# Per-head query loads for blocks 1 and 2 shared between the sync and GpSimd DMA queues, with a reordered mask in the first blocks

A Trainium2 kernel in raw Bass, reviewed for correctness before it was run.

## The reference

~~~python
import numpy as np
import jax
import jax.numpy as jnp
def _softmax(x, axis=-1):
    return jax.nn.softmax(x, axis=axis)
def _gelu(x):
    return jax.nn.gelu(x, approximate=True)
def _silu(x):
    return jax.nn.silu(x)
def _sigmoid(x):
    return jax.nn.sigmoid(x)
def _layernorm(x, axis=-1, eps=1e-05):
    m = jnp.mean(x, axis=axis, keepdims=True)
    v = jnp.var(x, axis=axis, keepdims=True)
    return (x - m) / jnp.sqrt(v + eps)
def _scatter_add(tgt, idx, src, axis=0):
    return tgt.at[idx].add(src)
def _segment_sum(src, seg, n):
    return jax.ops.segment_sum(src, seg, n)
kernel_name = 'mk_seq_postln_d1_jaxref_r8_310f0e'
def setup_inputs(seed: int=0):
    np.random.seed(seed)
    _w = jnp.asarray
    def _L0_attn_setup():
        import jax, jax.numpy as jnp
        import numpy as np
        EMBED_DIM = 128
        NUM_HEADS = 16
        HEAD_DIM = EMBED_DIM // NUM_HEADS
        BATCH = 2
        SEQ = 256
        BASE = 10000.0
        EPS = 1e-05
        def _lrpe(t, theta, offset=0):
            n = t.shape[-2]
            idx = (jnp.arange(n) + offset).reshape(1, -1, 1).astype(theta.dtype)
            ang = theta * idx
            return jnp.concatenate([t * jnp.cos(ang), t * jnp.sin(ang)], axis=-1)
        key = jax.random.key(seed)
        ks = jax.random.split(key, 8)
        d, h, hd = (EMBED_DIM, NUM_HEADS, HEAD_DIM)
        s = d ** (-0.5)
        x = jax.random.normal(ks[0], (BATCH, SEQ, d), dtype=jnp.float32)
        Wq = jax.random.normal(ks[1], (d, d), dtype=jnp.float32) * s
        Wk = jax.random.normal(ks[2], (d, d), dtype=jnp.float32) * s
        Wv = jax.random.normal(ks[3], (d, d), dtype=jnp.float32) * s
        Wo = jax.random.normal(ks[4], (d, d), dtype=jnp.float32) * s
        G1 = jax.random.normal(ks[5], (d, hd), dtype=jnp.float32) * s
        G2 = jax.random.normal(ks[6], (hd, d), dtype=jnp.float32) * hd ** (-0.5)
        gamma = jnp.ones((d,), jnp.float32)
        beta = jnp.zeros((d,), jnp.float32)
        theta = jnp.asarray((BASE ** (-2.0 / (h * hd) * np.arange(h * hd))).reshape(h, 1, hd), dtype=jnp.float32)
        return {'x': x, 'Wq': Wq, 'Wk': Wk, 'Wv': Wv, 'Wo': Wo, 'G1': G1, 'G2': G2, 'gamma': gamma, 'beta': beta, 'theta': theta}
    _L0_attn_in = _L0_attn_setup()
    def _L0_ffn_setup():
        import jax, jax.numpy as jnp
        import numpy as np
        B, S, H = (4, 256, 128)
        E, K = (8, 2)
        I_R, I_S = (4 * H, 8 * H)
        CAP_FACTOR = 1.25
        SCALE = 1.0
        key = jax.random.key(seed)
        ks = jax.random.split(key, 9)
        std = 0.02
        return {'x': jax.random.normal(ks[0], (B, S, H), jnp.float32), 'router_w': std * jax.random.normal(ks[1], (E, H), jnp.float32), 'rg': std * jax.random.normal(ks[2], (E, H, I_R), jnp.float32), 'ru': std * jax.random.normal(ks[3], (E, H, I_R), jnp.float32), 'rd': std * jax.random.normal(ks[4], (E, I_R, H), jnp.float32), 'sg': std * jax.random.normal(ks[5], (H, I_S), jnp.float32), 'su': std * jax.random.normal(ks[6], (H, I_S), jnp.float32), 'sd': std * jax.random.normal(ks[7], (I_S, H), jnp.float32)}
    _L0_ffn_in = _L0_ffn_setup()
    _d = {'L0_attn_x': _L0_attn_in['x'], 'L0_attn_Wq': _L0_attn_in['Wq'], 'L0_attn_Wk': _L0_attn_in['Wk'], 'L0_attn_Wv': _L0_attn_in['Wv'], 'L0_attn_Wo': _L0_attn_in['Wo'], 'L0_attn_G1': _L0_attn_in['G1'], 'L0_attn_G2': _L0_attn_in['G2'], 'L0_attn_gamma': _L0_attn_in['gamma'], 'L0_attn_beta': _L0_attn_in['beta'], 'L0_attn_theta': _L0_attn_in['theta'], 'L0_ffn_router_w': _L0_ffn_in['router_w'], 'L0_ffn_rg': _L0_ffn_in['rg'], 'L0_ffn_ru': _L0_ffn_in['ru'], 'L0_ffn_rd': _L0_ffn_in['rd'], 'L0_ffn_sg': _L0_ffn_in['sg'], 'L0_ffn_su': _L0_ffn_in['su'], 'L0_ffn_sd': _L0_ffn_in['sd']}
    _x0 = _d['L0_attn_x']
    _d['L0_attn_x'] = jax.random.normal(jax.random.fold_in(jax.random.key(seed), 1), (16, 512, 128), dtype=_x0.dtype)
    del _x0
    return _d
def reference(L0_attn_x, L0_attn_Wq, L0_attn_Wk, L0_attn_Wv, L0_attn_Wo, L0_attn_G1, L0_attn_G2, L0_attn_gamma, L0_attn_beta, L0_attn_theta, L0_ffn_router_w, L0_ffn_rg, L0_ffn_ru, L0_ffn_rd, L0_ffn_sg, L0_ffn_su, L0_ffn_sd):
    def _L0_attn_ref(x, Wq, Wk, Wv, Wo, G1, G2, gamma, beta, theta):
        import jax, jax.numpy as jnp
        import numpy as np
        EMBED_DIM = 128
        NUM_HEADS = 16
        HEAD_DIM = EMBED_DIM // NUM_HEADS
        BATCH = 2
        SEQ = 256
        BASE = 10000.0
        EPS = 1e-05
        def _lrpe(t, theta, offset=0):
            n = t.shape[-2]
            idx = (jnp.arange(n) + offset).reshape(1, -1, 1).astype(theta.dtype)
            ang = theta * idx
            return jnp.concatenate([t * jnp.cos(ang), t * jnp.sin(ang)], axis=-1)
        b, n, d = x.shape
        h, hd = (NUM_HEADS, HEAD_DIM)
        q = jax.nn.silu(x @ Wq)
        k = jax.nn.silu(x @ Wk)
        v = x @ Wv
        split = lambda t: t.reshape(b, n, h, hd).transpose(0, 2, 1, 3)
        q, k, v = (split(q), split(k), split(v))
        q = _lrpe(q, theta)
        k = _lrpe(k, theta)
        mask = jnp.tril(jnp.ones((n, n), dtype=x.dtype))
        energy = jnp.einsum('bhnd,bhmd->bhnm', q, k) * mask
        out = jnp.einsum('bhnm,bhmd->bhnd', energy, v)
        out = out.transpose(0, 2, 1, 3).reshape(b, n, d)
        out = out @ Wo
        gate = jax.nn.sigmoid(x @ G1 @ G2)
        out = out * gate
        mu = jnp.mean(out, axis=-1, keepdims=True)
        var = jnp.var(out, axis=-1, keepdims=True)
        out = (out - mu) / jnp.sqrt(var + EPS) * gamma + beta
        return out
    def _L0_ffn_ref(x, router_w, rg, ru, rd, sg, su, sd):
        import jax, jax.numpy as jnp
        import numpy as np
        B, S, H = (4, 256, 128)
        E, K = (8, 2)
        I_R, I_S = (4 * H, 8 * H)
        CAP_FACTOR = 1.25
        SCALE = 1.0
        b, s, h = x.shape
        T = b * s
        capacity = max(int(CAP_FACTOR * T / E), 1)
        xf = x.reshape(T, h)
        eps = jnp.finfo(x.dtype).eps
        xn = xf * jax.lax.rsqrt(jnp.mean(xf * xf, axis=-1, keepdims=True) + eps)
        logits = xn @ router_w.T
        probs = jax.nn.softmax(logits, axis=-1)
        topk_p, topk_i = jax.lax.top_k(probs, K)
        rw = topk_p / jnp.sum(topk_p, axis=-1, keepdims=True)
        one_hot = jax.nn.one_hot(topk_i, E, dtype=x.dtype)
        mask = one_hot.sum(1)
        wdense = (one_hot * rw[..., None]).sum(1)
        sel = mask.T.astype(bool)
        order = jnp.argsort(~sel, axis=1, stable=True)
        dispatch = order[:, :capacity]
        count = sel.sum(axis=1)
        valid = (jnp.arange(capacity)[None, :] < count[:, None]).astype(x.dtype)
        xg = xf[dispatch]
        gate = jax.nn.silu(jnp.einsum('ech,ehi->eci', xg, rg))
        up = jnp.einsum('ech,ehi->eci', xg, ru)
        eout = jnp.einsum('eci,eih->ech', gate * up, rd)
        w = jnp.take_along_axis(wdense.T, dispatch, axis=1)
        contrib = eout * (w * valid)[..., None]
        routed = jnp.zeros_like(xf).at[dispatch.reshape(-1)].add(contrib.reshape(-1, h))
        shared = jax.nn.silu(x @ sg) * (x @ su) @ sd
        return shared + SCALE * routed.reshape(b, s, h)
    x = L0_attn_x
    x = _layernorm(x + _L0_attn_ref(x, L0_attn_Wq, L0_attn_Wk, L0_attn_Wv, L0_attn_Wo, L0_attn_G1, L0_attn_G2, L0_attn_gamma, L0_attn_beta, L0_attn_theta), axis=-1)
    x = _layernorm(x + _L0_ffn_ref(x, L0_ffn_router_w, L0_ffn_rg, L0_ffn_ru, L0_ffn_rd, L0_ffn_sg, L0_ffn_su, L0_ffn_sd), axis=-1)
    return x
_drawn_inputs = setup_inputs
def setup_inputs(seed=0):
    import zlib
    import numpy as np
    out = dict(_drawn_inputs(seed))
    spreads = {'L0_attn_gamma': (1.0, 0.2), 'L0_attn_beta': (0.0, 0.1)}
    factors = {'L0_ffn_router_w': 8.0,
     'L0_ffn_rg': 8.0,
     'L0_ffn_ru': 8.0,
     'L0_ffn_rd': 8.0,
     'L0_ffn_sg': 3.431,
     'L0_ffn_su': 3.402,
     'L0_ffn_sd': 3.403}
    for name, (base, spread) in spreads.items():
        noise = np.random.default_rng([zlib.crc32(name.encode()), seed]).standard_normal(out[name].shape)
        drawn = base * np.exp(spread * noise) if base else spread * noise
        out[name] = jnp.asarray(drawn.astype(out[name].dtype))
    for name, factor in factors.items():
        out[name] = (out[name] * factor).astype(out[name].dtype)
    return out
~~~

## The kernel before

This version passed the check below.

Parts that the change does not touch are left out, as marked.

~~~python
import concourse.bass as bass
from concourse import mybir
from contextlib import ExitStack
f32 = mybir.dt.float32
f32r = mybir.dt.float32r
bf16 = mybir.dt.bfloat16
i32 = mybir.dt.int32
u32 = mybir.dt.uint32
ALU = mybir.AluOpType
ACT = mybir.ActivationFunctionType
AX = mybir.AxisListType
P = 128
D = 128
B, S = 16, 512
NC = S // P
T = 64
NS = S // T - 1
H, HD = 16, 8
E, FR, FS = 8, 512, 1024
CAP = int(1.25 * B * S / E)
SLOTS = E * CAP
RW = D + 3
NT = B * S
NOWHERE = 4.0 * NT
CT = CAP // P
LATE = 3
NB = 6
DIRECT = 10
EARLY = B - LATE
GROUPS = [(0, 4), (4, 4), (8, 2)]
EPS = 1e-5
EPS_RMS = 2.0 ** -23
FAR = 16384.0
TWO_PI = [6.28125, 0.0019350051879882812, 3.01991598e-07]
MAGIC = 12582912.0
PI_IN = 3.1415925
def build(nc, x, wqk, wvg, g1t, g2, wo, gamma, beta, theta, rwt, rg, ru, rd, sg, su, sd, out):
# ... lines 38 to 40 left out
    with ctx:
        def sb(name, shape, dt=f32):
            return ctx.enter_context(nc.sbuf_tensor(name, shape, dt))
        def sem(name):
            return ctx.enter_context(nc.semaphore(name))
        xg_d = nc.dram_tensor("dispatched_rows", [SLOTS, RW], f32, kind="Internal").ap()
        sum_d = nc.dram_tensor("summed_rows", [NT, D], f32, kind="Internal").ap()
        sum_b = sum_d.rearrange("(b p c) d -> b p (c d)", b=B, p=P)
        x1_d = nc.dram_tensor("x1_rows", [LATE, P, NC * D], f32, kind="Internal").ap()
# ... lines 50 to 65 left out
        COARSE, FINE = S // 32, 32
        PARTS = 2 * (COARSE + FINE)
# ... lines 68 to 82 left out
        QT = sb("QT", [P, 2, 2, 2, 2 * P])
        KT = sb("KT", [P, 2, 2, S])
        q_space = sb("QM", [P, 8 * S])
        QM = q_space[:, 0:4 * S].rearrange("p (g h t c n) -> p g h t c n", g=2, t=2, c=2, h=2)
        Kt = sb("Kt", [P, 2, NC, 256])
        VP = sb("VP", [P, 2, NC, 512])
        EM = sb("EM", [P, 2, 2, 8, T])
        SM = sb("SM", [P, NS, 128])
# ... lines 91 to 134 left out
        SF = 5
# ... lines 136 to 143 left out
        with nc.sbuf_tensor("hidden_rounded", [P, FS // P, S], f32r) as place:
# ... lines 145 to 159 left out
        EB2 = ctx.enter_context(nc.psum_tensor("energy_banks", [P, 2, 512], f32))
        EG2 = ctx.enter_context(nc.psum_tensor("energy_and_gate_banks", [P, 2, 512], f32))
        banks = [ctx.enter_context(nc.psum_tensor(f"bank{i}", [P, 512], f32)) for i in range(4)]
        PB, OB, SBK, GB, UB = banks[0:2], EG2[:, 0], banks[2], EG2[:, 1], banks[3]
        AV2 = EB2[:, :, 4 * T:8 * T]
        EB = [EB2[:, 0], EB2[:, 1], GB, UB]
# ... lines 166 to 171 left out
        pe_kt = sem("k_by_token")
        pe_E = sem("energies")
        pe_S = sem("state_summed")
        pe_av = sem("attention_out")
# ... lines 176 to 186 left out
        a_kt = sem("kt_ready"); a_out = sem("out_copied"); a_x1T = sem("x1T_ready"); a_tw = sem("route_tanh")
        v_xlo = sem("xlo_ready"); v_qk = sem("qk_turned"); v_mask = sem("energies_masked"); v_S = sem("state_masked")
        v_y = sem("gated"); v_bn = sem("stats"); v_ag = sem("moments"); v_lm = sem("means_negated"); v_ve = sem("variance_eps"); v_ln = sem("ln_steps")
        v_x1 = sem("x1_ready"); v_lg = sem("logits_copied"); v_rt = sem("route_steps"); v_M = sem("choices_ready")
# ... lines 191 to 194 left out
        g_fill = sem("dispatch_table_filled"); g_sc = (sem("rows_dispatched_even"), sem("rows_dispatched_odd"))
        g_q0 = (sem("first_q_by_head_first"), sem("first_q_by_head_second")); g_qm = (sem("q_by_head_first"), sem("q_by_head_second"))
        sp_x1 = sem("sums_stored"); xs_free = sem("sums_kept")
        e_ld = sem("expert_weights_loaded"); e_ldx = sem("expert_rows_loaded"); e_xT = sem("e_transposed"); e_gt = sem("e_gate"); e_gu = sem("e_up"); e_dn = sem("e_down")
        e_hi = sem("e_xhi"); e_lo = sem("e_xlo"); e_silu = sem("e_silu"); e_h = sem("e_hidden"); e_y = sem("e_copied")
        e_w = sem("e_weights_split"); s_ld = sem("shared_loaded"); sd_ld = sem("shared_down_loaded_again"); s_w = sem("shared_split")
        e_ix = sem("e_goal_steps"); e_goal = sem("e_goals")
        e_sc = (sem("e_scattered_even"), sem("e_scattered_odd"))
        m_ld = [sem(f"m_loaded{i}") for i in range(NB)]; m_st = [sem(f"m_stored{i}") for i in range(NB)]
        m_x1 = (sem("x1_loaded_even"), sem("x1_loaded_odd")); m_x1T = sem("m_x1_transposed"); m_a = sem("m_x1T_ready"); m_half = sem("m_last_half_down"); m_sum = sem("m_last_sum"); m_o2 = sem("m_last_rows")
        pe_again = sem("rows_turned_again")
        m_s = sem("m_shift"); sp_x1b = sem("x1_stored")
        m_bn = sem("m_stats"); m_ag = sem("m_moments"); m_ve = sem("m_variance_eps"); m_r = sem("m_rstd"); m_o = sem("m_normed")
        def need(eng, s, value):
            if value > 0:
                eng.wait_ge(s, value)
        def last(n):
            return min(n, B - 1)
        def within(b, lo, hi):
            return lo <= b <= hi
        def stage1(eng, step, blocks=range(-1, B)):
            for b in blocks:
                step(b, b % 2)
        def shared_turn(b):
            if 2 <= b < DIRECT + 2:
                return b - 2
            return None
        def spare_turn(b, k):
            return 2 * (b - DIRECT - 2) + k
        def dispatches(n):
            return P * (n // 2) if n > 1 else 0
        def loads_of_q(b):
            return P * b + P // 2 if b >= 0 else 0
        def q_by_head(eng, par, g2, h, loaded):
            rows = slice(16 * h, 16 * h + 16)
            eng.dma_start(QM[rows, g2, h % 2].rearrange("p t c n -> p (t c n)"),
                          QT[rows, par, g2].rearrange("p t n -> p (t n)")).then_inc(loaded, 16)
        products = KT[:, 0].rearrange("p i (a b) -> p i a b", b=FINE)
        coarse = [sines[:, i, 0:2 * COARSE].rearrange("p (t a) -> p t a", t=2).unsqueeze(3).broadcast_to([P, 2, COARSE, FINE])
                  for i in (0, 1)]
        fine = [sines[:, i, 2 * COARSE:PARTS].rearrange("p (t b) -> p t b", t=2).unsqueeze(2).broadcast_to([P, 2, COARSE, FINE])
                for i in (0, 1)]
        def down_T(q):
            return sf[:, (8 * q + 7) % SF]
        def gates_before(b, c):
            q = shared_turn(b)
            if q is not None:
                return 8 * q + (0, 1, 3, 6)[c]
            if not no_ffn(b):
                return 0
            return 8 * SPARE + spare_turn(b, 0) + ((0, 0, 1, 2) if b == DIRECT + 2 else (1, 2, 2, 2) if b == B - 1 else (1, 1, 2, 2))[c]
        def masks_before_spare(b, k):
            if b == DIRECT + 2:
                return 8 * b + (3, 5)[k]
            return 8 * b + ((-1, 1) if b == B - 1 else (-1, 3))[k]
        def normed_by_act(b):
            return shared_turn(b) is not None
        def normed_before(b):
            return min(max(b - 2, 0), DIRECT)
        def by_copy(w):
            return w.rearrange("p (h d t) -> p h t d", t=2, d=HD)
# ... lines 256 to 273 left out
        SPARE, RELOADED, AGAIN = DIRECT, DIRECT + 1, DIRECT + 2
        def rows_stored(b):
            return sum(16 if k < DIRECT + 4 else 32 for k in range(DIRECT + 2, b + 1) if k != B)
        EARLY_SUMS = [m for m in range(B) if m not in [late(i) for i in range(LATE)]]
        JOBS = [[(m, False) for m in EARLY_SUMS[0:3]]]
# ... lines 279 to 281 left out
        FIRST_JOB = [sum(len(x) for x in JOBS[:g]) for g in range(LATE + 1)]
        ALL_JOBS = [j for x in JOBS for j in x]
        block = ctx.enter_context(nc.Block())
        @block.sync
        def _(sp):
# ... lines 287 to 289 left out
            sp.dma_start(sq[:, 0], wqk).then_inc(ld_q, 16)
            for dst, src in [(g1t_s, g1t), (g2_s, g2), (wvg_s[:, 0:D], wvg)]:
                sp.dma_start(dst, src).then_inc(ld_g, 16)
            for dst, src in [(bet[:], beta.rearrange("(o d) -> o d", o=1).broadcast_to([P, D])), (wo_s[:], wo), (rwt_s[:], rwt),
# ... lines 294 to 302 left out
            def load_weights(e, par):
                sp.dma_start(wraw[:, par, 0], rg[e]).then_inc(e_ld, 16)
                sp.dma_start(wraw[:, par, 1], ru[e]).then_inc(e_ld, 16)
                sp.dma_start(wd[:, par], rd[e].rearrange("(f p) d -> p f d", p=P)).then_inc(e_ld, 16)
            def load_rows(e, par):
                sp.dma_start(xg[:, par], xg_r[e]).then_inc(e_ldx, 16)
            xg_r = xg_d.rearrange("(e p j) d -> e p j d", e=E, p=P)
            def step(b, par):
                if within(b, 0, 13):
                    need(sp, ld_x, 16 * (b + 2))
                    need(sp, pe_xT, b + 1)
                    need(sp, g_xb, b + 1)
                    sp.dma_start(xin[:, par], x_v[b + 2]).then_inc(ld_x, 16)
                if no_ffn(b) or b == B + 1:
                    need(sp, v_x1, 4 * (b - 1))
                    sp.dma_start(sum_b[b - 2].rearrange("p (c d) -> p c d", c=NC), x1[:, par, :, 0:D]).then_inc(sp_x1b, 16)
                    if b < DIRECT + 4:
                        sp.wait_ge(sp_x1b, rows_stored(b))
                        sp.dma_start(x1t[:, par].rearrange("p c d -> p (c d)"), sum_b[b - 2]).then_inc(m_x1[par], 16)
                    else:
                        n = [late(i) for i in range(LATE)].index(b - 2)
                        sp.dma_start(x1_d[n].rearrange("p (c d) -> p c d", c=NC), x1[:, par, :, 0:D]).then_inc(sp_x1b, 16)
                        sp.wait_ge(sp_x1b, rows_stored(b))
                def double(f, fp, i):
                    need(sp, a_silu, 4 * f + 2 * i + 2)
                    need(sp, pe_av, 4 * (f - 1))
                    need(sp, pe_E, 8 * (f - 1))
                    need(sp, pe_kt, 2 * (f - 2) + 2)
                    need(sp, g_qm[0], loads_of_q(f - 2))
                    need(sp, g_qm[1], loads_of_q(f - 2))
                    for g2 in (0, 1):
                        rows = sq[P // 2 * g2:P // 2 * (g2 + 1), i]
                        for t2 in (0, 1):
                            if i == 0:
                                sp.dma_start(QT[t2::2, fp, :, g2], rows.rearrange("p (t n) -> p t n", t=2)).then_inc(once_ld[0], 16)
                            else:
                                sp.dma_start(KT[t2::2, fp, g2], rows).then_inc(once_ld[1], 16)
                def keep_sum(q, m):
                    need(sp, v_xs, q + 1)
                    sp.dma_start(sum_b[m], xs[:, q % 2].rearrange("p c d -> p (c d)")).then_inc(sp_x1, 16)
                    need(sp, sp_x1, 16 * (q + 1))
                    sp.sem_inc(xs_free, 1)
                if projected_once(b + 1):
                    double(b + 1, 1 - par, 0)
                if shared_turn(b - 1) is not None:
                    keep_sum(shared_turn(b - 1), shared_turn(b - 1))
                if projected_once(b + 1):
                    double(b + 1, 1 - par, 1)
                if within(b, -1, 14):
                    if b == -1:
                        sp.wait_ge(z_qm, 1)
                    need(sp, v_qk, 4 * b + 6)
                    for g2 in (0, 1):
                        need(sp, pe_E, 8 * b + 4 * g2 + 4)
                        for h in range(4 if b == -1 else 8):
                            q_by_head(sp, 1 - par, g2, h, g_qm[g2])
                if b == B:
                    sp.wait_ge(pe_av, 4 * B)
                    sp.dma_start(sd_s, sd.rearrange("(f p) d -> p f d", p=P)).then_inc(sd_ld, 16)
                    load_weights(0, 0)
                    keep_sum(SPARE, DIRECT)
                if b == B + 1:
                    keep_sum(RELOADED, DIRECT + 1)
                    for n in (B, B + 1):
                        sp.wait_ge(g_sc[n % 2], dispatches(n))
                    load_rows(0, 0)
                    sp.wait_ge(e_ldx, 16)
                    load_rows(1, 1)
                    keep_sum(AGAIN, B - 2)
            stage1(sp, step, range(-1, B + 2))
            def step(e, par):
                if within(e, 0, E - 2):
                    need(sp, e_ld, 48 * (e + 1))
                    need(sp, e_w, 4 * e)
                    need(sp, e_dn, 3 * e)
                    load_weights(e + 1, 1 - par)
                if within(e, 0, E - 3):
                    need(sp, e_ldx, 16 * (e + 2))
                    need(sp, e_xT, 3 * (e + 1))
                    need(sp, e_goal, e + 1)
                    load_rows(e + 2, par)
            stage2(sp, step)
            def load_x1(n):
# ... lines 386 to 413 left out
        def _(gp):
# ... lines 415 to 469 left out
            gp.wait_ge(z_qm, 1)
            gp.wait_ge(v_qk, 2)
            for g2 in (0, 1):
                for h in range(4, 8):
                    q_by_head(gp, 0, g2, h, g_q0[g2])
            xg_r = xg_d.rearrange("(e p j) d -> e p (j d)", e=E, p=P)
            gp.wait_ge(ld_w, 4 * 16)
            def step(b, par):
# ... lines 478 to 480 left out
                    g.tensor_tensor(rs[:], ve[:], minus_half[:, 0:NC], ALU.pow).then_inc(g_r1, 1)
                    if normed_by_act(n):
                        need(gp, g_r1, n)
                        g.tensor_tensor(centred1[:], less_mean[:], rs[:], ALU.mult).then_inc(g_c1, 1)
                def split_shared(i):
                    hi, lo = (ws_hi[:, i], ws_lo[:, i]) if i < 2 else (flat(sd_hi), flat(sd_lo))
                    g.tensor_copy(hi, sraw[i]).then_inc(s_w, 1)
                    gp.wait_ge(s_w, 2 * i + 1)
                    g.tensor_tensor(lo, sraw[i], hi.bitcast(f32), ALU.subtract).then_inc(s_w, 1)
                def input_and_bias(n):
                    need(gp, ld_x, 16 * (n + 1))
                    need(gp, v_ln, 8 * (n - 1))
                    g.tensor_tensor(xb[:, n % 2], xin[:, n % 2], bet[:].unsqueeze(1).broadcast_to([P, NC, D]),
                                    ALU.add).then_inc(g_xb, 1)
                def dispatch(n, js):
                    need(gp, g_fill, P)
                    need(gp, v_slot, n - 1)
                    need(gp, v_e0, n - 1)
                    need(gp, v_tok, n - 1)
                    need(gp, a_tw, n - 1)
                    for j in js:
                        if n == B - 1 and j == 4:
                            first_rstd(B)
                        g.indirect_dma_start(out=xg_d, out_offset=bass.IndirectOffsetOnAxis(ap=slot[:, n % 2, j:j + 1], axis=0),
                                             in_=x1[:, n % 2, j % NC, :], in_offset=None, bounds_check=SLOTS - 1,
                                             oob_is_err=False).then_inc(g_sc[n % 2], 16)
                def fill(e):
                    gp.dma_start(xg_r[e], empty[:]).then_inc(g_fill, 16)
                if b in (1, 2):
                    gp.wait_ge(c_pool, 25)
                    gp.wait_ge(g_qm[1], loads_of_q(b))
                    need(gp, pe_E, 8 * b + 2)
                    fill(4 * b - 4)
                    if b == 1:
                        split_shared(2)
                    need(gp, pe_av, 4 * b + 1)
                    fill(4 * b - 3)
                    first_rstd(b)
                    need(gp, pe_av, 4 * b + 2)
                    fill(4 * b - 2)
                    need(gp, pe_av, 4 * b + 3)
                    fill(4 * b - 1)
                if 3 <= b < DIRECT + 2:
                    q = shared_turn(b)
                    need(gp, pe_av, 4 * b + 1)
                    dispatch(b - 1, (0,))
                    need(gp, pe_S, NS * b + 4)
                    dispatch(b - 1, (1,))
                    need(gp, pe_av, 4 * b + 2)
                    dispatch(b - 1, (2,))
                    first_rstd(b)
                    need(gp, pe_S, NS * b + 6)
                    dispatch(b - 1, (3,))
                    need(gp, pe_gt, 8 * q + 4)
                    dispatch(b - 1, (4,))
                    need(gp, pe_av, 4 * b + 3)
                    dispatch(b - 1, (5,))
                    need(gp, pe_kt, 2 * f + 2)
                    dispatch(b - 1, (6,))
                    need(gp, pe_gt, 8 * q + 7)
                    dispatch(b - 1, (7,))
                elif b == DIRECT + 2:
                    need(gp, pe_av, 4 * b + 1)
                    dispatch(b - 1, (0,))
                    need(gp, pe_S, NS * b + 4)
                    dispatch(b - 1, (1,))
                    first_rstd(b)
                    need(gp, pe_av, 4 * b + 2)
                    dispatch(b - 1, (2, 3, 4))
                    need(gp, pe_S, NS * b + 6)
                    dispatch(b - 1, (5,))
                    need(gp, pe_av, 4 * b + 3)
                    dispatch(b - 1, (6,))
                    need(gp, pe_E, 8 * b + 8)
                    dispatch(b - 1, (7,))
                elif DIRECT + 2 < b < B - 1:
# ... lines 557 to 571 left out
                    dispatch(b - 1, (6,))
                    need(gp, pe_E, 8 * b + 8)
                    dispatch(b - 1, (7,))
                elif b == B - 1:
                    need(gp, pe_av, 4 * b)
                    dispatch(b - 1, (0,))
                    need(gp, pe_S, NS * b + 2)
                    dispatch(b - 1, (1,))
                    need(gp, pe_av, 4 * b + 1)
                    dispatch(b - 1, (2, 3))
                    need(gp, pe_S, NS * b + 4)
                    dispatch(b - 1, (4, 5))
                    first_rstd(b)
                    need(gp, pe_av, 4 * b + 2)
                    dispatch(b - 1, (6,))
                    need(gp, pe_S, NS * b + 6)
                    dispatch(b - 1, (7,))
                if b == B - 1:
                    dispatch(b, (0,))
                if within(b, 1, B):
                    need(gp, v_ve, 2 * b)
                    g.tensor_tensor(rr[:, 1 - par], vq[:], minus_half[:].rearrange("p (a c) -> p a c", a=2),
                                    ALU.pow).then_inc(g_r2, 1)
                    if normed_by_act(b):
                        need(gp, g_r2, b)
                        g.tensor_tensor(centred2[:], less_mean2[:], rr[:, 1 - par, 0], ALU.mult).then_inc(g_c2, 1)
                if within(b, -1, 14) and not DIRECT + 1 < b < B - 2:
                    input_and_bias(f)
                if b == 0:
                    gp.wait_ge(s_ld, 48)
                    for i in (0, 1):
                        split_shared(i)
                if b >= B - 1:
                    dispatch(b, range(b == B - 1, 2 * NC))
            stage1(gp, step, range(-1, B + 2))
            gp.wait_ge(pe_vg, 2 * B)
            gp.wait_ge(pe_dn, SPARE + 1)
            def split(k, kp):
                for i in (0, 1):
                    need(gp, e_ld, 48 * (k + 1))
                    g.tensor_copy(we_hi[:, kp, i], wraw[:, kp, i]).then_inc(e_w, 1)
                    need(gp, e_w, 4 * k + 2 * i + 1)
                    g.tensor_tensor(we_lo[:, kp, i], wraw[:, kp, i], we_hi[:, kp, i].bitcast(f32),
                                    ALU.subtract).then_inc(e_w, 1)
            split(0, 0)
            gp.wait_ge(sp_x1, 16 * EARLY)
            gp.wait_ge(sp_x1b, rows_stored(B + 1))
            def step(e, par):
                if within(e, 0, E - 2):
                    split(e + 1, 1 - par)
                need(gp, e_goal, e + 1)
                need(gp, e_sc[1 - par], 8 * CT * (e + par))
                for n, (t0, cnt) in enumerate(GROUPS):
                    need(gp, e_y, 3 * e + n + 1)
                    for t in range(t0, t0 + cnt):
                        g.indirect_dma_start(out=sum_d, out_offset=bass.IndirectOffsetOnAxis(ap=goal_i[:, par, t:t + 1], axis=0),
                                             in_=ye[:, par, t, :], in_offset=None, bounds_check=NT - 1,
                                             oob_is_err=False, compute_op=ALU.add).then_inc(e_sc[par], 16)
            stage2(gp, step)
            def group(g):
                for n in range(FIRST_JOB[g], FIRST_JOB[g] + len(JOBS[g])):
# ... lines 633 to 640 left out
        def _(act):
# ... lines 642 to 651 left out
            def silu(f, par, i):
                if projected_once(f):
                    need(act, pe_qk, 4 * f + 2 * i + 2)
                    need(act, v_qk, 4 * f)
                    need(act, once_ld[i], 64 * (f - 3))
                    a.activation(sq[:, i], PB[i][:], ACT.Silu).then_inc(a_silu, 2)
                    return
                need(act, pe_qk, 4 * f + i + 1)
                need(act, v_qk, 4 * f + i - 1)
                if f == DIRECT + 3:
                    need(act, once_ld[i % 2], 64 * DIRECT)
# ... lines 663 to 982 left out
        def _(dve):
# ... lines 984 to 1018 left out
            def turn(f, fp, i):
                dst = QT[:, fp, :, i] if i < 2 else KT[:, fp, i % 2]
                if projected_once(f):
                    need(dve, once_ld[i // 2], 64 * (f - 2))
                    angles = table[:, i % 2].rearrange("p (t n) -> p t n", t=2) if i < 2 else table[:, i % 2]
                    v.tensor_tensor(dst, dst, angles, ALU.mult).then_inc(v_qk, 1)
                    return
                need(dve, a_silu, 4 * f + i + 1)
                need(dve, pe_av, 4 * (f - 1))
                if i < 2:
                    need(dve, g_qm[1], loads_of_q(f - 2))
                    if f == 2:
                        need(dve, g_q0[1], P // 2)
                activated, angles = sq[:, i % 2], table[:, i % 2]
                if i < 2:
                    activated, angles = (z.rearrange("p (g n) -> p g n", g=2) for z in (activated, angles))
                v.tensor_tensor(dst, activated, angles, ALU.mult).then_inc(v_qk, 1)
            def mask(b, par, c):
                if within(b, 0, B - 1):
                    need(dve, pe_av, 4 * b + c - 1)
                    for i in (0, 1):
                        need(dve, pe_E, 8 * b + 2 * c + i + 1)
                        v.tensor_tensor(EM[:, c % 2, i].rearrange("p (r h) n -> p r h n", r=2),
                                        (EG2, EB2)[i][:, :, 0:4 * T].rearrange("p r (h n) -> p r h n", h=4),
# ... lines 1043 to 1133 left out
            def two_best(b):
                R = 9 * (b - 2)
# ... lines 1136 to 1141 left out
            def choices(b, par):
                R = 9 * (b - 2)
# ... lines 1144 to 1172 left out
            def step(b, par):
# ... lines 1174 to 1189 left out
                    turn(f, fp, 1)
                    turn(f, fp, 2)
                    turn(f, fp, 3)
                    input_lo(1)
                def first_blocks():
                    mask_state(b, 0)
                    if b > 0:
                        input_lo()
                    mask(b, par, 0)
                    mask_state(b, 1)
                    turn(f, fp, 0)
                    if back:
                        gate_norm(b)
                    mask_state(b, 2)
                    mask(b, par, 1)
                    mask_state(b, 3)
                    turn(f, fp, 1)
                    mask_state(b, 4)
                    if back:
                        gate_moments(b)
                        centre(b)
                    mask(b, par, 2)
                    mask_state(b, 5)
                    turn(f, fp, 2)
                    turn(f, fp, 3)
                    if back:
                        add_input(b)
                    mask_state(b, 6)
                    if back:
                        second_moments(b)
                        mean_square(b)
                    mask(b, par, 3)
                def with_feed_forward():
                    mask_state(b, 0)
                    if shared_turn(b - 1) is not None:
                        hidden_lo(b - 1, 3)
                        hidden_lo(b - 1, 4)
                        scale_x1(b - 1, par)
                        for f7 in (5, 6, 7):
                            hidden_lo(b - 1, f7)
                    input_lo()
                    if shared_turn(b - 1) is None:
                        scale_x1(b - 1, par)
                    mask(b, par, 0)
                    mask_state(b, 1)
                    if shared_turn(b - 1) is not None:
                        slots(b - 1, 1 - par)
                    rows_of_block_lo()
                    mask_state(b, 2)
                    if shared_turn(b - 1) is not None:
                        shared_add(b - 3, x1[:, 1 - par, :, 0:D])
                    copy_logits(b)
                    two_best(b)
                    choices(b, par)
                    shared_hidden(b, 0)
                    mask(b, par, 1)
                    mask_state(b, 3)
                    hidden_lo(b, 0)
                    gate_norm(b)
                    turn(f, fp, 0)
# ... lines 1250 to 1253 left out
                    shared_hidden(b, 2)
                    mask(b, par, 2)
                    mask_state(b, 5)
                    hidden_lo(b, 1)
# ... lines 1258 to 1265 left out
                    shared_hidden(b, 5)
                    mask(b, par, 3)
                    read_positions(b)
                    second_moments(b)
# ... lines 1270 to 1272 left out
                def with_spare_pairs():
                    s0, s1 = spare_turn(b, 0), spare_turn(b, 1)
                    mask_state(b, 0)
                    if b == DIRECT + 2:
# ... lines 1277 to 1281 left out
                        input_lo()
                        mask(b, par, 0)
                        mask_state(b, 1)
                        slots(b - 1, 1 - par)
# ... lines 1286 to 1289 left out
                        gate_norm(b)
                        mask(b, par, 1)
                        mask_state(b, 3)
                        turn(f, fp, 1)
# ... lines 1294 to 1297 left out
                        two_best(b)
                        mask(b, par, 2)
                        mask_state(b, 5)
                        turn(f, fp, 2)
# ... lines 1302 to 1307 left out
                        mask_state(b, 6)
                        mask(b, par, 3)
                        read_positions(b)
                        second_moments(b)
                        mean_square(b)
                    else:
                        input_lo()
                        slots(b - 1, 1 - par)
                        mask(b, par, 0)
                        mask_state(b, 1)
                        hidden_lo(b - 1, spare_turn(b - 1, 1), SPARE)
# ... lines 1319 to 1321 left out
                        turn(f, fp, 0)
                        mask(b, par, 1)
                        mask_state(b, 3)
                        gate_norm(b)
# ... lines 1326 to 1330 left out
                        gate_moments(b)
                        mask(b, par, 2)
                        mask_state(b, 5)
                        turn(f, fp, 2)
# ... lines 1335 to 1339 left out
                        add_input(b)
                        mask(b, par, 3)
                        read_positions(b)
                        second_moments(b)
                        mean_square(b)
                def last_block():
                    s0, s1 = spare_turn(b, 0), spare_turn(b, 1)
                    mask_state(b, 0)
                    slots(b - 1, 1 - par)
                    mask(b, par, 0)
                    mask_state(b, 1)
                    hidden_lo(b - 1, spare_turn(b - 1, 1), SPARE)
# ... lines 1352 to 1355 left out
                    shared_hidden(b, s1, SPARE)
                    mask(b, par, 1)
                    mask_state(b, 3)
                    gate_moments(b)
# ... lines 1360 to 1363 left out
                    choices(b, par)
                    mask(b, par, 2)
                    mask_state(b, 5)
                    centre(b)
# ... lines 1368 to 1370 left out
                    read_positions(b)
                    mask(b, par, 3)
                    slots(b, par)
                    second_moments(b)
# ... lines 1375 to 1574 left out
        def _(pe):
# ... lines 1576 to 1635 left out
                            if k > 0:
                                o = T * half + 32 * j
                                ins = t.matmul(AV2[o:o + 32, s, cols], SM[rows, k - 1, 32 * half:32 * half + 32],
                                               QT[rows, par, c // 2, half, P * (c % 2) + T * s:P * (c % 2) + T * (s + 1)],
                                               start=True, stop=False)
                    if crossed:
                        ins.then_inc(pe_sm, 1)
            def attend(b, par, c):
                need(pe, pe_sm, 4 * b + c + 1)
                cols = slice(T * c, T * (c + 1))
                for i in range(4):
                    for s in (0, 1):
                        keys = slice(T * s, T * (s + 1))
                        for j in range(4):
                            h = 4 * j + i
                            ins = t.matmul(AV2[32 * j:32 * j + 32, s, cols], VP[keys, par, c, 32 * h:32 * h + 32],
                                           EM[keys, c % 2, h % 8 // 4, h % 4 // 2 * 4 + h // 8 * 2 + h % 2],
                                           start=(2 * c + s == 0 and i == 0), stop=(i == 3))
                ins.then_inc(pe_av, 1)
            def step(b, par):
                f, fp = b + 1, 1 - par
                front, core = within(b, -1, 14), within(b, 0, B - 1)
                back, route = within(b, 1, B), within(b, 2, B + 1)
                def energies(c):
                    if c == 0:
                        need(pe, v_qk, 4 * b + 4)
                    if c % 2 == 0:
                        need(pe, g_qm[c // 2], loads_of_q(b))
                        if b == 0:
                            need(pe, g_q0[c // 2], P // 2)
                    need(pe, v_mask, 8 * b + 2 * c)
                    need(pe, a_out, 4 * b + c)
                    need(pe, a_sf, gates_before(b, c))
                    for t2 in (0, 1):
                        for s in (0, 1):
                            tok = slice(T * s, T * (s + 1))
                            for r in range(4):
                                rows = slice(32 * r, 32 * r + 32)
                                ins = t.matmul((EG2, EB2)[r // 2][T * s:T * (s + 1), r % 2, 2 * T * t2:2 * T * (t2 + 1)],
                                               KT[rows, par, t2, P * c + T * s:P * c + T * (s + 1)],
                                               QM[rows, c // 2, :, t2, c % 2, tok], start=True, stop=True)
                                if t2 == 1 and s == 1 and r % 2 == 1:
                                    ins.then_inc(pe_E, 1)
                def state(c, i):
                    k = 2 * c + i
                    if k == NS:
                        return
                    if k == 0:
                        need(pe, a_kt, 2 * b + 2)
                        need(pe, a_v, 4 * b + 4)
                        if b <= DIRECT + 2:
                            need(pe, v_pos, b)
                    need(pe, v_S, NS * b + k)
                    tok = slice(T * i, T * (i + 1))
                    for half in (0, 1):
                        for j in range(4):
                            ins = t.matmul(SBK[32 * j:32 * j + 32, 32 * half:32 * half + 32],
                                           Kt[tok, par, c, P * half + 32 * j:P * half + 32 * j + 32],
# ... lines 1694 to 1757 left out
                def keys_turned():
                    need(pe, v_qk, 4 * f + 4)
                    for i in (0, 1):
                        need(pe, a_v, 4 * f + 2 * i + 2)
# ... lines 1762 to 2120 left out
def kernel(**inputs):
# ... lines 2122 to 2131 left out
    arrays = {
        "x": x, "wqk": _np.concatenate([doubled(d["Wq"]), doubled(d["Wk"])], axis=1), "wv": d["Wv"],
        "g1t": d["G1"].T, "g2": d["G2"], "wo": d["Wo"], "gamma": d["gamma"], "beta": d["beta"], "theta": theta,
        "rwt": d["router_w"].T, "rg": d["rg"], "ru": d["ru"], "rd": d["rd"], "sg": d["sg"], "su": d["su"], "sd": d["sd"],
    }
    arrays = {f"in_{k}": _np.ascontiguousarray(v) for k, v in arrays.items()}
    nc = _bacc.Bacc("TRN2", target_bir_lowering=False, num_devices=1)
    args = [nc.dram_tensor(k, v.shape, _mybir.dt.from_np(v.dtype), kind="ExternalInput").ap() for k, v in arrays.items()]
    args.append(nc.dram_tensor("out_x", (B, S, D), _mybir.dt.float32, kind="ExternalOutput").ap())
# ... lines 2141 to 2144 left out
~~~

## The change

For the first three blocks, the sync queue now loads heads 0 to 3 of the per-head query buffer `QM` and the GpSimd queue loads heads 4 to 7. Previously only block 0 was shared this way. The split shortens the issue time of sixteen small DMAs in blocks where GpSimd is lightly loaded. The counts expected on `g_qm` and `g_q0` move into `loads_of_q` and `half_loads_of_q`, and the fourth energy mask of the first blocks is issued before the second layer norm's statistics.

~~~diff
--- before.py
+++ after.py
@@ -223,9 +223,13 @@
             return 2 * (b - DIRECT - 2) + k
         def dispatches(n):
             return P * (n // 2) if n > 1 else 0
         def loads_of_q(b):
-            return P * b + P // 2 if b >= 0 else 0
+            if b < 0:
+                return 0
+            return P // 2 * (b + 1) if b < 3 else P * b - P // 2
+        def half_loads_of_q(b):
+            return P // 2 * (b + 1)
         def q_by_head(eng, par, g2, h, loaded):
             rows = slice(16 * h, 16 * h + 16)
             eng.dma_start(QM[rows, g2, h % 2].rearrange("p t c n -> p (t c n)"),
                           QT[rows, par, g2].rearrange("p t n -> p (t n)")).then_inc(loaded, 16)
@@ -327,10 +331,12 @@
                     need(sp, a_silu, 4 * f + 2 * i + 2)
                     need(sp, pe_av, 4 * (f - 1))
                     need(sp, pe_E, 8 * (f - 1))
                     need(sp, pe_kt, 2 * (f - 2) + 2)
-                    need(sp, g_qm[0], loads_of_q(f - 2))
-                    need(sp, g_qm[1], loads_of_q(f - 2))
+                    for g2 in (0, 1):
+                        need(sp, g_qm[g2], loads_of_q(f - 2))
+                        if f < 5:
+                            need(sp, g_q0[g2], half_loads_of_q(f - 2))
                     for g2 in (0, 1):
                         rows = sq[P // 2 * g2:P // 2 * (g2 + 1), i]
                         for t2 in (0, 1):
                             if i == 0:
@@ -353,9 +359,9 @@
                         sp.wait_ge(z_qm, 1)
                     need(sp, v_qk, 4 * b + 6)
                     for g2 in (0, 1):
                         need(sp, pe_E, 8 * b + 4 * g2 + 4)
-                        for h in range(4 if b == -1 else 8):
+                        for h in range(4 if b < 2 else 8):
                             q_by_head(sp, 1 - par, g2, h, g_qm[g2])
                 if b == B:
                     sp.wait_ge(pe_av, 4 * B)
                     sp.dma_start(sd_s, sd.rearrange("(f p) d -> p f d", p=P)).then_inc(sd_ld, 16)
@@ -505,11 +511,17 @@
                                              in_=x1[:, n % 2, j % NC, :], in_offset=None, bounds_check=SLOTS - 1,
                                              oob_is_err=False).then_inc(g_sc[n % 2], 16)
                 def fill(e):
                     gp.dma_start(xg_r[e], empty[:]).then_inc(g_fill, 16)
+                def upper_heads(g2):
+                    need(gp, v_qk, 4 * f + 2)
+                    need(gp, pe_E, 8 * b + 4 * g2 + 4)
+                    for h in range(4, 8):
+                        q_by_head(gp, 1 - par, g2, h, g_q0[g2])
                 if b in (1, 2):
                     gp.wait_ge(c_pool, 25)
                     gp.wait_ge(g_qm[1], loads_of_q(b))
+                    gp.wait_ge(g_q0[1], half_loads_of_q(b))
                     need(gp, pe_E, 8 * b + 2)
                     fill(4 * b - 4)
                     if b == 1:
                         split_shared(2)
@@ -517,10 +529,14 @@
                     fill(4 * b - 3)
                     first_rstd(b)
                     need(gp, pe_av, 4 * b + 2)
                     fill(4 * b - 2)
+                    if b == 1:
+                        upper_heads(0)
                     need(gp, pe_av, 4 * b + 3)
                     fill(4 * b - 1)
+                    if b == 1:
+                        upper_heads(1)
                 if 3 <= b < DIRECT + 2:
                     q = shared_turn(b)
                     need(gp, pe_av, 4 * b + 1)
                     dispatch(b - 1, (0,))
@@ -600,8 +616,10 @@
                 if b == 0:
                     gp.wait_ge(s_ld, 48)
                     for i in (0, 1):
                         split_shared(i)
+                    upper_heads(0)
+                    upper_heads(1)
                 if b >= B - 1:
                     dispatch(b, range(b == B - 1, 2 * NC))
             stage1(gp, step, range(-1, B + 2))
             gp.wait_ge(pe_vg, 2 * B)
@@ -1214,12 +1232,12 @@
                     turn(f, fp, 3)
                     if back:
                         add_input(b)
                     mask_state(b, 6)
+                    mask(b, par, 3)
                     if back:
                         second_moments(b)
                         mean_square(b)
-                    mask(b, par, 3)
                 def with_feed_forward():
                     mask_state(b, 0)
                     if shared_turn(b - 1) is not None:
                         hidden_lo(b - 1, 3)
@@ -1660,10 +1678,10 @@
                     if c == 0:
                         need(pe, v_qk, 4 * b + 4)
                     if c % 2 == 0:
                         need(pe, g_qm[c // 2], loads_of_q(b))
-                        if b == 0:
-                            need(pe, g_q0[c // 2], P // 2)
+                        if b < 3:
+                            need(pe, g_q0[c // 2], half_loads_of_q(b))
                     need(pe, v_mask, 8 * b + 2 * c)
                     need(pe, a_out, 4 * b + c)
                     need(pe, a_sf, gates_before(b, c))
                     for t2 in (0, 1):
~~~

## The check

The check is the build for the chip, then a run in the instruction-level simulator with its race detector on. The run must end, and the outputs must be finite and agree with the reference within bounds. The ways it can end:

A. it passes
B. a data race: two accesses to the same memory (SBUF, PSUM or DRAM) that nothing orders, a PSUM bank conflict among them
C. a semaphore race: a wait that different increments can meet, or an increment or clear that is not ordered with a wait and can change what the wait sees
D. deadlock or hang: instructions wait on each other for ever, whether the build finds the cycle, the simulator stops, or the run times out
E. NaN or inf turns up in an output or on the way
F. wrong values: finite, but they differ from the reference by more than the check allows
G. a read of memory that was never written or still holds another tile's data, or an access out of bounds
H. the build refuses the kernel: no space, an operand or instruction that the hardware rules do not allow, or a check of the builder such as low-precision accumulation
I. the chip stops the program with an error

## The review, before the run

**Counts on `g_qm`.** The sync queue issues `range(4 if b < 2 else 8)` loads of 16 each for block f = b+1. Blocks 0, 1 and 2 therefore add 64 each, and later blocks add 128. The totals are 64, 128, 192, 320, 448. `loads_of_q` gives 64·(b+1) below 3, then 128·3−64 = 320 and 128·4−64 = 448. At b = 11 it gives 1344 = 192 + 9·128, the value `turn` needs at f = 13. The formula matches every trip.

**Counts on `g_q0`.** The GpSimd prologue adds 64 per half, and `upper_heads` at b = 0 and b = 1 adds 64 each. The totals 64, 128, 192 equal `half_loads_of_q(0..2)`. PE waits on them under `if b < 3`. No wait asks for more than 192.

**QM overwritten while PE reads it.** QM has one copy. `upper_heads` waits `need(gp, pe_E, 8 * b + 4 * g2 + 4)`. Each `energies(c)` adds 2, so 8b+4 means c = 0, 1 are done with half 0, and 8b+8 means c = 2, 3 are done with half 1. This is the sync queue's own condition. Heads 0–3 and 4–7 are different partitions, so the two queues do not write the same bytes.

**Write after write, and groups of increments.** The Trainium skill's DMA page says queue order does not order two DMAs; only the full semaphore count does. Block 1's GpSimd loads follow `pe_E`, and PE reached that only after `g_q0` ≥ 64. Block 2's loads likewise follow PE's wait for 128. Block 3's eight sync loads need `pe_E` 20 and 24, which follow PE's wait for 192. Each group of four is complete before the next begins, so no threshold can be met by a mixture. The unchanged DVE wait `g_q0[1], P // 2` at f = 2 still names only the first group.

**QT read, then overwritten.** `upper_heads` reads parity 1−par after `v_qk` ≥ 4f+2, that is after turns 0 and 1.
- Block 1's QT is overwritten by `double(3)`. It now waits 128 on both halves of `g_qm` and `g_q0`.
- Block 2's QT is overwritten by `double(4)`, which waits 192.
- `if f < 5` then ends correctly, because block 3 is loaded by sync alone.
- Block 0's QT is overwritten by `turn(2)`. Its wait `pe_av` ≥ 4 follows PE's waits for both halves, so naming only `g_q0[1]` there is enough.

**Deadlock at b = 0.** GpSimd does `input_and_bias(1)`, waits `s_ld`, splits, then waits `v_qk` 6 and `pe_E` 4 and 8. PE's block-0 energies need only the prologue's loads. Sync at b = 1 needs `g_xb` 2, which is produced before `upper_heads`.

**Deadlock at b = 1.** `first_rstd(1)`, which DVE's `add_input` needs, precedes both `upper_heads` calls. `upper_heads(0)` needs `turn(2,1)` and `energies(1)`, both ahead of `centre`. `upper_heads(1)` needs `pe_E` 16, so `v_mask` 14 and three copied outputs. None of these needs the later `g_r2` or block 2's `g_xb`. At b = 2, GpSimd waits for 192 on `g_q0[1]`, which it issued itself one step earlier.

**Moved mask.** `mask(b, par, 3)` waits `pe_av` 4b+2 and `pe_E` up to 8b+8. Statistics and masks increment different semaphores. A cycle would need PE to want block 1's second statistics before `energies(3)`, but they feed `x1`, first scaled at b = 2. `with_feed_forward` already uses this order. `energies(3)` waits `a_out` 4b+3, so ACT has finished copying the earlier chunks from those PSUM banks.

**Shapes and numerics.** `q_by_head` is unchanged, so partitions, zeroed halves and dtype stay as before. No arithmetic changes.

**Least trusted place.** `upper_heads` now sits behind `gp.wait_ge(s_ld, 48)`. If those loads were issued in a step after block 1's energies, PE and GpSimd would wait on each other. The shown sync step issues none of them, so a prologue load is likely. A hard-coded `g_qm` total in an omitted part would also hang, but every visible use goes through `loads_of_q`.

Chances: A 89, B 3, C 2, D 4, E 0.3, F 0.7, G 0.4, H 0.5, I 0.1.

Forecast: A

## The result

The version passed the check. It also gave the right result on a Trainium2 chip.

## Which parts matter

Each of these was run through the same check:

- the change without its part at lines 331 to 357 (from `need(sp, g_qm[0], loads_of_q(f - 2))`) of the kernel before: failed with a data race ("RaceCondition: Single-core race (core 0) / WRITE(QM) without proper synchronization with prior op WRITE(QM) that updates first_q_by_head_first to 80, but this WRITE only waited on first_q_by_head_first >= 64. Both are SDMA packets (numbered per (queue, engine) ring, over the whole run, in the order their producers registered them): prior is packets on SWDGE queue 0 (qPoolDynamic) engines 0,1,2,3,4,5,6,7,8,9,10,11,12,13,14,15 (#8 on engine 0); current is packets on HWDGE queue of SP (qSPDynamicHW) engines 0,1,2,3,4,5,6,7,8,9,10,11,12,13,14,15 (#27 on engi")

## Why

The version passes. The one run with a part left out shows that sync's part must go together with the GpSimd loads.

**Two queues writing `QM`.** After the change, GpSimd loads heads 4 to 7 at b = 0 and b = 1 through `upper_heads`. Sync must stop loading them in the same trips, and `for h in range(4 if b < 2 else 8):` does that. `rows = slice(16 * h, 16 * h + 16)` then puts the two queues on disjoint partitions, 0–63 and 64–127.

The run without the part at lines 331 to 357 put back `range(4 if b == -1 else 8)` on sync and left `upper_heads` on GpSimd. Both queues then wrote heads 4 to 7, and the detector reported WRITE(QM) against WRITE(QM).

The numbers fit. The prologue brings `g_q0[0]` to 64, so the first load of `upper_heads(0)` at b = 0 brings it to 80, the value in the message. Sync knew only 64. It has no wait on `g_q0` in that version. The 64 reaches it through `need(sp, pe_E, 8 * b + 4 * g2 + 4)`, because PE's block-0 energies waited for 64.

**Added waits in `double`.** The left-out part also contained the `g_q0` waits in `double`, so the run does not test them alone. By reading, they repeat an order already there. At f = 3, `need(sp, pe_E, 8 * (f - 1))` asks for 16, the end of block 1's energies. Among those, PE waits for 128 on `g_q0[0]` before c = 0 and on `g_q0[1]` before c = 2, so both are met before the count reaches 16. The detector credits such indirect order, as the 64 shows. Dropping only these waits: not run.

**Counts.** Sync adds 64 per half for each of blocks 0, 1 and 2, then 128. `loads_of_q` gives 64, 128, 192, 320, which matches.

Suppose the old formula had stayed. In PE's code, block 1's wait on `g_qm[0]` for 192 stands before block 1's energy matmuls. In sync's code, the loads at b = 1 that would bring the total from 128 to 192 stand behind `pe_E` ≥ 12. PE would wait for sync's loads and sync for PE's energies, for ever (not run).

**PE's read of heads 4 to 7.** `need(pe, g_q0[c // 2], half_loads_of_q(b))` under `if b < 3` asks for 64, 128, 192. Kept at `if b == 0`, it would let PE read rows 64–127 of `QM` for blocks 1 and 2 while GpSimd's loads were still in flight (not run).

**`QM` used again.** `upper_heads` waits `need(gp, pe_E, 8 * b + 4 * g2 + 4)`, so the half it overwrites has been read. It also waits `v_qk` for 4f+2, so both `QT` halves are turned.

**The moved mask.** `mask(b, par, 3)` waits `pe_av` 4b+2, so the `EM` slot of chunk 1 is free. `energies(3)` asks `v_mask` only for 8b+6, the first three masks. That the new order adds no cycle is shown by the run that passed. This part alone: not run.

The evidence does not settle whether the split saves time, what the extra `g_q0[1]` wait before `fill` protects, or whether each other edit is needed by itself.

## On a chip

This version also gave the right result on a Trainium2 chip, so the simulator's verdict was borne out there for the run made. A simulator pass alone does not show how GpSimd's descriptor generation and VectorE's two-port modes, which share SBUF ports according to the Trainium skill's page "SBUF — State Buffer", change the timing of the moved loads. No timing is shown.

## The review in hindsight

The forecast was right. The deciding step was that heads 0–3 and 4–7 lie in different partitions, "so the two queues do not write the same bytes", together with the count of sync's issues from `range(4 if b < 2 else 8)`. The run with that edit left out, along with the `g_q0` waits in `double`, failed at exactly that point, with a write against a write on `QM`.

One step is right but leaves something out. For `QT`, the review says `double(3)` "now waits 128 on both halves of `g_qm` and `g_q0`", and that wait does order the overwrite. `need(sp, pe_E, 8 * (f - 1))` just above orders it as well, since PE waits for the same 128 on each half within block 1's energies. The review used an argument of this kind for `turn(2)` three bullets later.

The doubt about `s_ld` was sensible, because the loads that raise it are in lines left out. The run shows that the wait is met.

## What to carry to other kernels

When part of a set of loads moves to another queue, check that the old queue stops issuing exactly that part in exactly those trips. If both still write it and nothing orders the two writes, the result is a write-against-write race, as the run with sync's edit left out showed. Then recount every running total on the old and the new semaphore for each trip, at every wait that uses it. Work out also which waits already follow from another engine's wait: the race message here credited sync with a value that, in the code shown, reached it through PE's wait.
